# A change to a kernel

A Trainium2 kernel in raw Bass. Each change is traced through the code before it is run; then its result is given, and at the end why.

## The inputs

The reference program's inputs, by name, type and shape:

~~~text
x: float32 [16, 128, 256]
ctx_2048: float32 [16, 128, 256]
L0_attn_w_qkv: float32 [6144, 256]
L0_attn_w_o: float32 [256, 2048]
L0_xattn_Wq: float32 [128, 128]
L0_xattn_bq: float32 [128]
L0_xattn_Wk: float32 [128, 128]
L0_xattn_bk: float32 [128]
L0_xattn_Wv: float32 [128, 128]
L0_xattn_bv: float32 [128]
L0_xattn_Wo: float32 [128, 128]
L0_xattn_bo: float32 [128]
L0_ffn_gate_w: float32 [8, 256]
L0_ffn_shared_gate_w: float32 [1, 256]
L0_ffn_shared_gate_up_w: float32 [1408, 256]
L0_ffn_shared_down_w: float32 [256, 704]
L0_ffn_w13: float32 [8, 352, 256]
L0_ffn_w2: float32 [8, 256, 176]
L1_attn_Ws: float32 [256, 32]
L1_attn_Wa: float32 [256, 32]
L1_attn_Wo: float32 [256, 256]
L1_attn_bo: float32 [256]
L1_xattn_w: float32 [256]
L1_xattn_u: float32 [256]
L1_ffn_norm_w: float32 [256]
L1_ffn_gate_w: float32 [16, 256]
L1_ffn_gate_b: float32 [16]
L1_ffn_w1: float32 [16, 512, 256]
L1_ffn_b1: float32 [16, 512]
L1_ffn_w2: float32 [16, 256, 256]
L1_ffn_b2: float32 [16, 256]
~~~

## The kernel

This version passes the check below. Parts that the changes do not touch are left out, as marked.

~~~python
from contextlib import ExitStack
import concourse.bass as bass
import numpy as np
# ... lines 4 to 9 stand in the diff
P = 128
B = 16
D = 256
KC = D // P
H = 16
HD = 128
G = 4
HG = H // G
GW = HG * HD
WINDOW = 64
NEG = -3.0e38
EPS = 1e-5
def reached(eng, sem, count):
    if not isinstance(count, int) or count > 0:
        eng.wait_ge(sem, count)
class Room:
    def __init__(self, nc, stack, prefix, banks):
        self.nc, self.stack, self.prefix, self.banks = nc, stack, prefix, list(banks)
        self.taken = []
    def sb(self, name, shape, dt=F32):
        return self.stack.enter_context(self.nc.sbuf_tensor(f"{self.prefix}_{name}", shape, dt))
# ... lines 31 to 36 left out
    def sems(self, names):
        return [self.sem(n) for n in names.split()]
# ... lines 39 to 43 left out
class RowNorm:
# ... lines 45 to 68 left out
            m = self.nc.vector.bn_stats(self.all_moments[:, b], self.X[:, b * D:(b + 1) * D])
            m.then_inc(self.moments_ready, 1)
        self.in_loop = False
    def scalar_part(self, act):
        act.wait_ge(self.stats_ready, B)
        self.nc.scalar.activation(self.root[:], self.stats[:, :, 1], ACT.Sqrt,
                                  bias=self.eps[:]).then_inc(self.root_ready, 1)
    def vector_part(self, dve):
        nc = self.nc
        dve.wait_ge(self.moments_ready, B)
        for b in range(B):
            nc.vector.bn_aggr(self.stats[:, b], self.all_moments[:, b]).then_inc(self.stats_ready, 1)
        dve.wait_ge(self.root_ready, 1)
        nc.vector.reciprocal(self.rstd[:], self.root[:]).then_inc(self.rstd_ready, 1)
        dve.wait_ge(self.rstd_ready, 1)
        if self.in_loop:
            dve.wait_ge(self.kept, B)
        for b in range(B):
# ... lines 87 to 92 stand in the diff
    cos = room.sb("cos", [P, HD])
    sin = room.sb("sin", [P, HD])
    mask = room.sb("mask", [P, P])
    xin = room.sb("xin", [P, D])
    xT = room.sb("xT", [P, KC, P])
    t1 = room.sb("t1", [P, 2, GW])
    t2 = room.sb("t2", [P, 2, GW])
    qk = room.sb("qk", [P, 2, GW])
    qkT = room.sb("qkT", [P, 2, GW])
    v = room.sb("v", [P, G, GW])
    s = room.sb("s", [P, HG, P])
    p = room.sb("p", [P, HG, P])
    negmax = room.sb("negmax", [P, HG])
    total = room.sb("total", [P, HG])
    inverse = room.sb("inverse", [P, HG])
    pT = room.sb("pT", [P, HG, P])
    oT = room.sb("oT", [P, HG, P])
    norm = RowNorm(nc, room, X, eps)
    qkv_ps = [room.ps([P, GW]) for n in ("q_ps", "k_ps", "v_ps")]
    turn_ps = room.ps([P, GW])
    y_ps = room.ps([P, GW])
# ... lines 114 to 129 left out
    def sequences(eng, unit, tail):
        for g in range(G):
            unit(0, g)
        with eng.Fori(1, B - 1) as b:
# ... lines 134 to 137 left out
    def live(b, g, back=0):
        return not isinstance(b, int) or 0 <= b * G + g - back < B * G
    def has_next(b):
        return not isinstance(b, int) or b + 1 < B
    with nc.Block() as block:
# ... lines 143 to 166 left out
        def _(act):
# ... lines 168 to 173 left out
            def copy_xT(b):
                act.wait_ge(xT_done, b + 1)
                nc.scalar.copy(xT[:].rearrange("p c t -> p (c t)"), turn_ps[:, 0:D]).then_inc(xT_copied, 1)
            def unit(b, g):
                u = b * G + g
                if live(b, g, 1):
                    for i in range(2):
                        act.wait_ge(turned[i], u)
                        reached(act, s_made, u - 1)
                        nc.scalar.copy(qkT[:, i], turn_ps[:]).then_inc(copied[i], 1)
                if live(b, g, 2):
                    act.wait_ge(pT_made, u - 1)
                    reached(act, o_made, u - 2)
                    nc.scalar.copy(pT[:], pT_ps[:]).then_inc(pT_copied, 1)
                if live(b, g):
                    act.wait_ge(made[2], u + 1)
                    reached(act, o_made, u - 3)
                    nc.scalar.copy(v[:, g], qkv_ps[2][:]).then_inc(taken[2], 1)
# ... lines 192 to 200 left out
                if live(b, g, 2):
                    act.wait_ge(o_made, u - 1)
                    reached(act, wo_done, u - 2)
                    nc.scalar.copy(oT[:], o_ps[:]).then_inc(oT_copied, 1)
# ... lines 205 to 208 left out
        def _(pe):
            def turn(i, b, g):
                u = b * G + g
                pe.wait_ge(rotated[i], u)
                if i == 0:
                    reached(pe, copied[1], u - 1)
                    if g == 0 and has_next(b - 1 if isinstance(b, int) else b):
# ... lines 216 to 222 left out
            def project(i, b, g):
                u = b * G + g
                reached(pe, taken[i], u)
                if i == 0:
                    if g == 0:
                        pe.wait_ge(xT_copied, b + 1)
                    if isinstance(b, int) and b == 0:
# ... lines 230 to 239 left out
            def project_heads(b, g):
                u, gh = b * G + g, (g - 3) % G
                pe.wait_ge(oT_copied, u - 2)
                if isinstance(b, int) and u == 3:
# ... lines 244 to 246 left out
                for h in range(HG):
                    m = nc.tensor.matmul(y_ps[:, 0:D], oT[:, h], wo[:, gh * HG + h],
# ... lines 249 to 290 left out
        def _(dve):
            half = HD // 2
            def rotate(i, b, g):
# ... lines 294 to 300 left out
                nc.vector.tensor_tensor(c[:, :, 0:half], src[:, :, half:HD],
                                        sin[:, None, 0:half].to_broadcast([P, HG, half]), ALU.mult)
                nc.vector.tensor_tensor(c[:, :, half:HD], src[:, :, 0:half],
                                        sin[:, None, half:HD].to_broadcast([P, HG, half]),
                                        ALU.mult).then_inc(taken[i], 1)
            def unit(b, g):
# ... lines 307 to 316 left out
                if g == 2 and live(b, g, 6):
                    dve.wait_ge(wo_done, b * G)
                    nc.vector.tensor_tensor(norm.row[:], X[:, bass.ds((b - 1) * D, D)], y_ps[:, 0:D],
# ... lines 320 to 332 left out
def cross_attention(nc, room, A, X, ident, eps, ctx, ctx_loaded):
# ... lines 334 to 340 left out
    R = 4
# ... lines 342 to 379 left out
    def rounds(eng, work):
        for r in range(R - 1):
            work(r, r)
        with eng.Fori(R - 1, B - R, R) as r:
# ... lines 384 to 387 left out
    def exists(b):
        return not isinstance(b, int) or 0 <= b < B
    with nc.Block() as block:
        @block.sync
        def _(sp):
            def stack(b, j):
# ... lines 394 to 397 left out
                if isinstance(b, int) and b < R:
# ... lines 399 to 402 left out
                for n, m, k in RUNS:
                    rows = slice(n * FD, (n + m) * FD)
# ... lines 405 to 407 left out
            def work(r, j):
                if exists(r - 1):
                    sp.wait_ge(shift_ready, r)
                    for n in range(NPAR):
                        sp.dma_start(QS[(j - 1) % R][SHIFT + n:SHIFT + n + 1],
                                     shift[n * H:(n + 1) * H]).then_inc(shifted, 16)
                if exists(r + 1):
                    stack(r + 1, (j + 1) % R)
# ... lines 416 to 421 left out
        def _(pool):
            nc.gpsimd.memset(zero[:], 0.0).then_inc(zero_ready, 1)
            def split(b):
                pool.wait_ge(part0, b + 1)
                nc.gpsimd.tensor_tensor(rest[:], full[:], part[:, 0], ALU.subtract).then_inc(rest0, 1)
                pool.wait_ge(part1, b + 1)
                nc.gpsimd.tensor_tensor(part[:, 2], rest[:], part[:, 1], ALU.subtract).then_inc(part2, 1)
            def work(r, j):
                if isinstance(r, int) and r < R - 1:
                    for n in (0, 1) if r == 0 else (r + 1,):
                        nc.gpsimd.memset(V[n][:, :, :, FD + 1:VW], 0.0)
                        nc.gpsimd.memset(V[n][:, :, :, FD:FD + 1], 1.0).then_inc(v_cleared, 1)
                if exists(r):
                    reached(pool, v_made, r - 1)
                    nc.gpsimd.tensor_copy(cin[j % 2][:], ctx[:, bass.ds(r * D, D)]).then_inc(cin_ready, 1)
                if exists(r + 1):
                    split(r + 1)
# ... lines 439 to 442 left out
        def _(act):
            def take_qk(b):
# ... lines 445 to 451 left out
                nc.scalar.copy(part[:, 0], full[:]).then_inc(part0, 1)
            def second_part(b):
                act.wait_ge(rest0, b + 1)
                nc.scalar.copy(part[:, 1], rest[:]).then_inc(part1, 1)
            def work(r, j):
                for h in range(H):
# ... lines 458 to 461 left out
                    if h == 1 and exists(r - 3):
                        act.wait_ge(pv_done, H * (r - 2))
                        nc.scalar.copy(oT[:, 2:4], o_ps[1][:]).then_inc(oT_copied, 1)
# ... lines 465 to 468 left out
                    if h == 5 and exists(r - 1):
                        act.wait_ge(pair_turned, r)
                        reached(act, shifted, 32 * (r - 1))
                        nc.scalar.copy(shift[:], a_ps[0:NPAR * H, 1]).then_inc(shift_ready, 1)
# ... lines 473 to 476 left out
                    if h == 9 and exists(r - 2):
                        act.wait_ge(pv_done, H * (r - 2) + H // 2)
                        nc.scalar.copy(oT[:, 0:2], o_ps[0][:]).then_inc(oT_copied, 1)
                    if h == 13 and exists(r):
                        act.wait_ge(v_made, r + 1)
                        if isinstance(r, int) and r < R - 1:
                            act.wait_ge(v_cleared, r + 2)
                        nc.scalar.copy(V[j][:, :, :, 0:FD],
# ... lines 485 to 494 left out
        def _(pe):
# ... lines 496 to 499 left out
            def attend(r, i, h):
                if h == 0:
                    pe.wait_ge(v_ready, r - 1)
                if h % (H // 2) == 0:
                    half = 2 * h // H
                    reached(pe, oT_copied, 2 * (r - 3) + 1 + half)
# ... lines 506 to 511 left out
            def work(r, j):
                i = (j - 2) % R
                for h in range(H):
# ... lines 515 to 535 left out
                    if h == 3 and exists(r - 3):
# ... lines 537 to 544 left out
                        for c, to in enumerate((a_ps, b_ps)):
# ... lines 546 to 587 left out
        def _(dve):
# ... lines 589 to 598 left out
            def work(r, j):
                for g in range(H):
# ... lines 601 to 614 left out
                    if isinstance(r, int) and r == 0 and g in (0, 5, 10):
                        clear(g // 5 + 1)
                if exists(r):
# ... lines 618 to 622 left out
                    nc.vector.tensor_tensor(pair[:, :, 1], negmax[:], high[:],
                                            ALU.subtract).then_inc(pair_ready, 1)
# ... lines 625 to 631 left out
def ffn(nc, room, A, X, ident, eps):
    E, W, SW = 8, 176, 704
    GROUPS = [(e * W, W, e) for e in range(E)] + [(E * W + at, min(256, SW - at), E) for at in range(0, SW, 256)]
# ... lines 635 to 637 left out
    CHUNKS = list(range(0, INNER, P))
# ... lines 639 to 642 left out
    R = 2
# ... lines 644 to 663 left out
    up_ps = [room.ps([P, 512]) for j in range(3)]
    hT_ps = [room.ps([P, 4, P]) for j in range(2)]
    y_ps = room.ps([P, 512])
# ... lines 667 to 672 left out
    hT_made, hT_copied, down_done = room.sems("hT_made hT_copied down_done")
    r_made, r_taken, r_max, e_ready, r_inv, p_ready = room.sems("r_made r_taken r_max e_ready r_inv p_ready")
    best_ready, list_ready, left_ready, weight_ready = room.sems("best_ready list_ready left_ready weight_ready")
    def rounds(eng, work):
        for r in range(R):
            work(r, r)
        with eng.Fori(R, B - R - 1, R) as r:
# ... lines 680 to 683 left out
    def exists(b):
        return not isinstance(b, int) or 0 <= b < B
    with nc.Block() as block:
        @block.sync
        def _(sp):
            sp.dma_start(w_router[:], A["f_router"]).then_inc(w_loaded, 16)
            for k, (at, n, e) in enumerate(GROUPS):
                cols = slice(2 * at, 2 * (at + n))
                sp.dma_start(w_up[:, :, cols], A["f_up"][:, :, cols]).then_inc(up_loaded[k], 16)
# ... lines 693 to 695 left out
        def _(pool):
            def copy(b):
                reached(pool, x_turned, b)
                nc.gpsimd.tensor_copy(xin[:], X[:, bass.ds(b * D, D)]).then_inc(xin_ready, 1)
            def work(r, j):
                if exists(r + 1):
                    copy(r + 1)
            copy(0)
            rounds(pool, work)
        @block.scalar
        def _(act):
            def copy_xT(b, j):
                act.wait_ge(x_turned, b + 1)
                nc.scalar.copy(xT[j][:], x_ps[:, 0].rearrange("p (c t) -> p c t", c=KC)).then_inc(xT_copied, 1)
# ... lines 710 to 713 left out
            def work(r, j):
                for k in range(NG):
                    n = GROUPS[k][1]
                    if exists(r):
                        act.wait_ge(up_made, r * NG + k + 1)
                        reached(act, gate_ready, r * NG + LAST[k])
                        nc.scalar.activation(th[k % 3][:, 0:n], up_ps[k % 3][:, 0:n],
                                             ACT.Tanh, scale=0.5).then_inc(th_ready, 1)
                    if k < NB and exists(r - 1):
                        act.wait_ge(hT_made, (r - 1) * NB + k + 1)
                        reached(act, down_done, (r - 1) * NB + k - 1)
                        m = 4 if k < NB - 1 else 1
                        nc.scalar.copy(hT[k % 2][:, 0:m], hT_ps[k % 2][:, 0:m]).then_inc(hT_copied, 1)
                    if k == 7 and exists(r + 1):
                        copy_xT(r + 1, 1 - j)
                if exists(r + 1):
                    router_exp(r + 1)
# ... lines 731 to 735 left out
        def _(pe):
# ... lines 737 to 747 left out
            def down(b, k):
# ... lines 749 to 751 left out
                for n, c in enumerate(BUNDLES[k]):
                    m = nc.tensor.matmul(y_ps[:, 0:D], hT[k % 2][:, n], w_down[:, c],
                                         start=(c == 0), stop=(c == len(CHUNKS) - 1))
                m.then_inc(down_done, 1)
            def work(r, j):
                for k in range(NG):
                    if k < NB and exists(r - 1):
# ... lines 759 to 761 left out
                        for n, c in enumerate(BUNDLES[k]):
                            at = CHUNKS[c]
                            m = nc.tensor.transpose(hT_ps[k % 2][:, n], hid[:, at:at + P], ident[:])
                        m.then_inc(hT_made, 1)
                    if exists(r):
                        at, n, e = GROUPS[k]
                        reached(pe, h_ready, r * NG + LAST[k])
                        if isinstance(r, int) and r == 0:
                            pe.wait_ge(up_loaded[k], 16)
                        for c in range(KC):
                            m = nc.tensor.matmul(up_ps[k % 3][:, 0:2 * n], xT[j][:, c],
                                                 w_up[:, c, 2 * at:2 * (at + n)],
# ... lines 774 to 779 left out
                    if k == NG - 1 and isinstance(r, int) and r == 0:
# ... lines 781 to 789 left out
        def _(dve):
# ... lines 791 to 814 left out
            def work(r, j):
                for k in range(NG):
                    if exists(r):
                        at, n, e = GROUPS[k]
                        dve.wait_ge(th_ready, r * NG + k + 1)
                        nc.vector.scalar_tensor_tensor(gate[k % 2][:, 0:n], th[k % 3][:, 0:n], 1.0,
                                                       up_ps[k % 3][:, 0:n], ALU.add, ALU.mult).then_inc(gate_ready, 1)
                        dve.wait_ge(gate_ready, r * NG + k + 1)
                        if exists(r - 1):
                            dve.wait_ge(hT_made, (r - 1) * NB + 1 + (at + n - 1) // (4 * P))
                        nc.vector.scalar_tensor_tensor(hid[:, at:at + n], gate[k % 2][:, 0:n], weight[:, e:e + 1],
                                                       up_ps[k % 3][:, n:2 * n], ALU.mult, ALU.mult).then_inc(h_ready, 1)
                    if k == 8 and exists(r - 1):
                        dve.wait_ge(down_done, r * NB)
                        nc.vector.tensor_tensor(norm.row[:], X[:, bass.ds((r - 1) * D, D)], y_ps[:, 0:D],
                                                ALU.add).then_inc(norm.row_ready, 1)
                        norm.put(dve, r - 1)
                if exists(r + 1):
                    route(r + 1)
# ... lines 834 to 839 left out
def low_rank_attention(nc, room, A, X, ident, eps):
    RANK = 32
    SCALE = float(1.0 / np.sqrt(np.float32(RANK)))
    R = 4
# ... lines 844 to 864 left out
    y_ps = room.ps([P, 512])
# ... lines 866 to 872 left out
    def rounds(eng, work, last):
# ... lines 874 to 876 left out
        with eng.Fori(n, B - R + 1, R) as r:
# ... lines 878 to 881 left out
    def exists(b):
        return not isinstance(b, int) or 0 <= b < B
    with nc.Block() as block:
# ... lines 885 to 893 left out
            def work(r, j):
                if exists(r):
                    reached(pool, norm.row_ready, r - 5)
                    reached(pool, o_made, r - R + 1)
                    nc.gpsimd.tensor_copy(xin[j][:], X[:, bass.ds(r * D, D)]).then_inc(xin_ready, 1)
                if exists(r - 2):
                    if not exists(r):
                        pool.wait_ge(norm.row_ready, r - 5)
                    nc.gpsimd.tensor_tensor(xb[(j - 2) % R][:], X[:, bass.ds((r - 2) * D, D)], bo[:],
                                            ALU.add).then_inc(xb_ready, 1)
# ... lines 904 to 906 left out
        def _(act):
            def work(r, j):
                i, k = j % 2, (j - 1) % 2
                if exists(r - 1):
                    act.wait_ge(sa_made, r)
                    reached(act, s_made, r - 2)
                    nc.scalar.copy(sa[k][:], sa_ps[0:RANK, 0:2 * P].rearrange("p (c t) -> p c t", c=2)).then_inc(sa_copied, 1)
                if exists(r - 3):
                    act.wait_ge(o_made, r - 2)
                    reached(act, y_made, r - 4)
                    nc.scalar.copy(oT[k][:], o_ps[:, 0:D].rearrange("p (c t) -> p c t", c=KC)).then_inc(oT_copied, 1)
                if exists(r):
                    act.wait_ge(x_turned, r + 1)
                    reached(act, sa_made, r - 1)
                    nc.scalar.copy(xT[i][:], x_ps[:, 0:D].rearrange("p (c t) -> p c t", c=KC)).then_inc(xT_copied, 1)
                if exists(r - 2):
                    act.wait_ge(pT_made, r - 1)
                    reached(act, o_made, r - 3)
                    nc.scalar.copy(pT[i][:], pT_ps[:, 0:P]).then_inc(pT_copied, 1)
# ... lines 926 to 933 left out
        def _(pe):
            def work(r, j):
# ... lines 936 to 950 left out
                if exists(r - 3):
                    pe.wait_ge(oT_copied, r - 2)
                    reached(pe, norm.row_ready, r - 3)
                    for c in range(KC):
                        m = nc.tensor.matmul(y_ps[:, 0:D], oT[k][:, c], wo[:, c],
# ... lines 956 to 975 left out
        def _(dve):
            def work(r, j):
                k = (j - 1) % 2
                if exists(r - 1):
                    dve.wait_ge(s_made, r)
                    reached(dve, e_ready, r - 2)
                    nc.vector.scalar_tensor_tensor(sc[k][:], s_ps[:, 0:P], SCALE, mask[:], ALU.mult,
                                                   ALU.add).then_inc(s_taken, 1)
                    dve.wait_ge(s_taken, r)
                    nc.vector.tensor_reduce(negmax[k][:], sc[k][:], AX.X, ALU.max, negate=True).then_inc(max_ready, 1)
                if exists(r - 3):
                    dve.wait_ge(y_made, r - 2)
                    dve.wait_ge(xb_ready, r - 2)
                    nc.vector.tensor_tensor(norm.row[:], xb[(j - 3) % R][:], y_ps[:, 0:D], ALU.add).then_inc(norm.row_ready, 1)
                    norm.put(dve, r - 3)
                if exists(r - 1):
                    dve.wait_ge(e_ready, r)
                    nc.vector.reciprocal(inverse[:], total[k][:]).then_inc(inv_ready, 1)
                    dve.wait_ge(inv_ready, r)
                    nc.vector.tensor_scalar(p[k][:], p[k][:], inverse[:], None, ALU.mult).then_inc(p_ready, 1)
# ... lines 996 to 998 left out
def wkv(nc, room, A, X, ident, eps):
    BG = 4
# ... lines 1001 to 1029 left out
    y_ps = [room.ps([P, BG, P]) for j in range(2)]
# ... lines 1031 to 1037 left out
    def rounds(eng, work):
        for r in range(4):
            work(r, r % 2, r // 2)
        with eng.Fori(2, NG) as g:
# ... lines 1042 to 1045 left out
    def exists(u):
        return not isinstance(u, int) or 0 <= u < U
# ... lines 1048 to 1051 left out
    with nc.Block() as block:
        @block.sync
        def _(sp):
            def work(r, c, g):
                if exists(r):
                    reached(sp, turned, r - 1)
                    sp.dma_start(vin[c][:], part(A["ctx"], g, c)).then_inc(v_loaded[c], 16)
# ... lines 1059 to 1063 left out
        def _(pool):
            def work(r, c, g):
                if exists(r):
                    reached(pool, turned, r - 1)
                    nc.gpsimd.tensor_copy(xin[c][:], part(X, g, c)).then_inc(xin_ready, 1)
                i = 1 - c
                if exists(r - 1):
                    pool.wait_ge(ex_ready, r)
                    reached(pool, p_ready, r - 1)
                    nc.gpsimd.tensor_tensor(ev[:, :, 1:], ex[i][:, ENTER, :, 1:], v[i][:], ALU.mult).then_inc(ev_ready, 1)
                    reached(pool, num_ready, r - 1)
                    nc.gpsimd.tensor_tensor(enter[:], ex[i][:, NEW, :, 1:], v[i][:], ALU.mult).then_inc(enter_ready, 1)
                    pool.wait_ge(q_ready, r)
                    nc.gpsimd.tensor_tensor(den1[:], ex[i][:, OLD, :, 1:], qs[:, :, 0:P], ALU.mult).then_inc(den1_ready, 1)
                    pool.wait_ge(den1_ready, r)
                    reached(pool, inv_ready, r - 1)
                    nc.gpsimd.tensor_tensor(den[:], den1[:], ex[i][:, NEW, :, 1:], ALU.add).then_inc(den_ready, 1)
                if exists(r):
                    pool.wait_ge(o_ready, r + 1)
                    reached(pool, ex_ready, r - 1)
                    nc.gpsimd.tensor_tensor(arg[c][:, ENTER], k[c][:, :, 1:], o[c][:, :, 1:], ALU.subtract)
                    pool.wait_ge(no_ready, r + 1)
                    nc.gpsimd.tensor_tensor(arg[c][:, OLD], o[c][:, :, 0:P], no[:], ALU.subtract).then_inc(arg_pool, 1)
# ... lines 1087 to 1095 left out
        def _(act):
            def work(r, c, g):
                if exists(r):
                    act.wait_ge(turned, r + 1)
                    reached(act, den_ready, r - 1)
                    nc.scalar.copy(k[c][:, :, 1:], k_ps[c][:])
                    nc.scalar.copy(v[c][:], v_ps[c][:]).then_inc(kv_copied, 1)
                    act.wait_ge(arg_dve, r + 1)
                    act.wait_ge(arg_pool, r + 1)
                    reached(act, num_ready, r - 1)
                    nc.scalar.activation(ex[c][:, :, :, 1:].rearrange("p k b t -> p (k b) t"),
                                         arg[c][:].rearrange("p k b t -> p (k b) t"), ACT.Exp).then_inc(ex_ready, 1)
# ... lines 1108 to 1111 left out
        def _(pe):
            def work(r, c, g):
                if exists(r):
                    pe.wait_ge(xin_ready, r + 1)
                    pe.wait_ge(v_loaded[c], 16 * (g + 1))
                    reached(pe, kv_copied, r - 1)
                    for n in range(BG):
                        nc.tensor.transpose(k_ps[c][:, n], xin[c][:, n], ident[:])
                        m = nc.tensor.transpose(v_ps[c][:, n], vin[c][:, n], ident[:])
                    m.then_inc(turned, 1)
                if exists(r - 2):
                    pe.wait_ge(y_ready, r - 1)
                    reached(pe, added, r - 3)
                    for n in range(BG):
                        m = nc.tensor.transpose(y_ps[c][:, n], y[c][:, n], ident[:])
                    m.then_inc(y_turned, 1)
            rounds(pe, work)
        @block.vector
        def _(dve):
            def work(r, c, g):
                if exists(r):
# ... lines 1133 to 1142 left out
                    nc.vector.scalar_tensor_tensor(arg[c][:, CARRY], o[c][:, :, 0:P], w, o[c][:, :, 1:], ALU.add,
                                                   ALU.subtract)
                    dve.wait_ge(no_ready, r + 1)
                    nc.vector.scalar_tensor_tensor(arg[c][:, NEW], k[c][:, :, 1:], u, no[:], ALU.add,
                                                   ALU.subtract).then_inc(arg_dve, 1)
# ... lines 1148 to 1167 left out
                if exists(r - 2):
                    dve.wait_ge(y_turned, r - 1)
                    nc.vector.tensor_tensor(part(X, g - 1, c), part(X, g - 1, c), y_ps[c][:], ALU.add).then_inc(added, 1)
# ... lines 1171 to 1176 left out
                                        ALU.add).then_inc(ready, 1)
            dve.wait_ge(ready, 2 * KC)
            rounds(dve, work)
            norm.all_rows(dve, added, U)
            norm.vector_part(dve)
def mixture(nc, room, A, X, ident, eps):
    E, I, TOP = 16, 256, 4
    IC = I // P
    LIMIT, ALPHA = 7.0, 1.702
    PAD = E + 8 - TOP
    NT = 512
    TT = B * P // NT
    TB = NT // P
    R = 2
    norm_w = room.sb("norm_w", [P, KC])
    w_gate = room.sb("w_gate", [P, KC, E])
    b_gate = room.sb("b_gate", [P, E])
    b2 = room.sb("b2", [E, D])
# ... lines 1195 to 1206 stand in the diff
    left = room.sb("left", [P, PAD])
    negmax = [room.sb(f"negmax{j}", [P, 1]) for j in range(R)]
    chosen = [room.sb(f"chosen{j}", [P, E]) for j in range(R)]
    expd = [room.sb(f"expd{j}", [P, E]) for j in range(R)]
    kept = room.sb("kept", [P, E])
    total = room.sb("total", [P, 1])
    inverse = room.sb("inverse", [P, 1])
    gates1 = [room.sb(f"gates1_{j}", [P, E]) for j in range(R)]
    gates = room.sb("gates", [P, B * E])
    gT = [room.sb(f"gT{j}", [E, P]) for j in range(R)]
    a = [room.sb(f"a{j}", [P, NT]) for j in range(2)]
    sg = [room.sb(f"sg{j}", [P, NT]) for j in range(2)]
# ... lines 1219 to 1224 stand in the diff
    x_ps, l_ps, g_ps, b_ps = up_ps[0][0], up_ps[0][1], up_ps[1][0], up_ps[1][1]
    w_loaded, filled, squared, rms_ready, scale_ready = room.sems("w_loaded filled squared rms_ready scale_ready")
    w1_loaded = room.sems("w1_loaded0 w1_loaded1")
    w2_loaded = room.sems("w2_loaded0 w2_loaded1")
    tin_ready, t_turned, t_copied, t_kept = room.sems("tin_ready t_turned t_copied t_kept")
    l_made, l_ready, best_ready, list_ready, left_ready = room.sems("l_made l_ready best_ready list_ready left_ready")
    nm_ready, chosen_ready, e_ready, kept_ready, total_ready, inv_ready, g_ready, g_kept = room.sems(
        "nm_ready chosen_ready e_ready kept_ready total_ready inv_ready g_ready g_kept")
# ... lines 1233 to 1238 stand in the diff
            work(r, r % R)
        with eng.Fori(4, B - 1, R) as r:
            for j in range(R):
                work(r + j, j)
        for r in range(B, B + 4):
            work(r, r % R)
    def exists(b):
        return not isinstance(b, int) or 0 <= b < B
    U = E * TT
    def experts(eng, work):
        for e in range(R):
            for tt in range(TT):
                work(e, tt, e)
        with eng.Fori(R, E - 1, R) as e:
            for j in range(R):
# ... lines 1254 to 1259 stand in the diff
        @block.sync
        def _(sp):
            def load(e, j):
                sp.dma_start(w1[j][:].rearrange("p c i h n -> p (c i h n)"),
                             A["m_w1"][bass.ds(e, 1)].rearrange("o p n -> (o p) n")).then_inc(w1_loaded[j], 16)
                sp.dma_start(w2[j][:].rearrange("p c n -> p (c n)"),
                             A["m_w2"][bass.ds(e, 1)].rearrange("o p n -> (o p) n")).then_inc(w2_loaded[j], 16)
            for dst, name in ((norm_w, "m_norm"), (w_gate, "m_gate"), (b2, "m_b2"), (b1, "m_b1")):
                sp.dma_start(dst[:], A[name]).then_inc(w_loaded, 16)
            sp.dma_start(b_gate[:], A["m_bgate"].partition_broadcast(P)).then_inc(w_loaded, 16)
            for e in range(R):
# ... lines 1271 to 1277 stand in the diff
                sp.wait_ge(w2_loaded[j], 16 * E // R)
        @block.gpsimd
        def _(pool):
            def work(r, j):
                if exists(r - 1):
                    pool.wait_ge(t_copied, r)
                    for c in range(KC):
                        m = nc.gpsimd.tensor_copy(tT[:, bass.ds((r - 1) * P + c * B * P, P)], tT1[1 - j][:, c])
                    m.then_inc(t_kept, 1)
# ... lines 1287 to 1292 stand in the diff
                    for ic in range(IC):
# ... lines 1294 to 1300 stand in the diff
            def work(r, j):
                if exists(r - 1):
                    act.wait_ge(t_turned, r)
                    reached(act, t_kept, r - 2)
                    reached(act, l_made, r - 2)
                    for c in range(KC):
                        m = nc.scalar.mul(tT1[1 - j][:, c], x_ps[:, c * P:(c + 1) * P], norm_w[:, c:c + 1])
                    m.then_inc(t_copied, 1)
                if exists(r - 2):
                    act.wait_ge(chosen_ready, r - 1)
                    reached(act, kept_ready, r - 3)
                    nc.scalar.activation(expd[j][:], logits[j][:, 0:E], ACT.Exp, bias=negmax[j][:]).then_inc(e_ready, 1)
                if exists(r - 3):
# ... lines 1314 to 1319 stand in the diff
                    for ic in range(IC):
# ... lines 1321 to 1326 stand in the diff
            m.then_inc(squared, 1)
            act.wait_ge(squared, 1)
# ... lines 1329 to 1334 stand in the diff
        def _(pe):
            def work(r, j):
                if exists(r - 3):
                    pe.wait_ge(g_ready, r - 2)
                    reached(pe, g_copied, r - 3)
                    nc.tensor.transpose(g_ps[0:E, 0:P], gates1[1 - j][:], ident[:]).then_inc(g_turned, 1)
                if exists(r - 1):
                    pe.wait_ge(t_copied, r)
                    reached(pe, l_ready, r - 1)
                    for c in range(KC):
                        m = nc.tensor.matmul(l_ps[:, 0:E], tT1[1 - j][:, c], w_gate[:, c],
                                             start=(c == 0), stop=(c == KC - 1))
                    m.then_inc(l_made, 1)
                if exists(r):
                    pe.wait_ge(tin_ready, r + 1)
                    reached(pe, t_copied, r)
                    for c in range(KC):
                        m = nc.tensor.transpose(x_ps[:, c * P:(c + 1) * P], tin[j][:, c * P:(c + 1) * P], ident[:])
                    m.then_inc(t_turned, 1)
                if exists(r - 3):
                    pe.wait_ge(g_copied, r - 2)
                    reached(pe, b2_added, r - 3)
                    nc.tensor.matmul(b_ps[:, 0:D], gT[1 - j][:], b2[:], start=True, stop=True).then_inc(b2_made, 1)
            def unit(e, tt, j):
# ... lines 1359 to 1389 stand in the diff
            pe.wait_ge(t_kept, B)
            pe.wait_ge(b2_added, B)
            experts(pe, unit)
        @block.vector
        def _(dve):
            def work(r, j):
                if exists(r):
                    reached(dve, t_turned, r - 1)
                    nc.vector.tensor_scalar(tin[j][:], X[:, bass.ds(r * D, D)], scale[:, bass.ds(r, 1)], None,
                                            ALU.mult).then_inc(tin_ready, 1)
                if exists(r - 3):
                    dve.wait_ge(b2_made, r - 2)
                    row = X[:, bass.ds((r - 3) * D, D)]
                    nc.vector.scalar_tensor_tensor(row, row, 2.0, b_ps[:, 0:D], ALU.mult,
                                                   ALU.add).then_inc(b2_added, 1)
                if exists(r - 2):
                    dve.wait_ge(e_ready, r - 1)
                    nc.vector.tensor_tensor(kept[:], expd[j][:], chosen[j][:], ALU.mult).then_inc(kept_ready, 1)
# ... lines 1408 to 1427 left out
                    nc.vector.match_replace(left[:], places[:], logits[i][:], NEG).then_inc(left_ready, 1)
                    dve.wait_ge(left_ready, r)
                    nc.vector.tensor_tensor(chosen[i][:], left[:, 0:E], logits[i][:, 0:E],
                                            ALU.not_equal).then_inc(chosen_ready, 1)
            def unit(e, tt, j):
                u = e * TT + tt
                if live(e, tt):
                    for ic in range(IC):
                        n = u * IC + ic
                        dve.wait_ge(up_made, 2 * n + 1)
                        reached(dve, ag_ready, n - 1)
                        nc.vector.tensor_scalar(a[ic][:], up_ps[ic][0][:], b1[:, bass.ds(e, 1), 0, ic],
                                                LIMIT, ALU.add, ALU.min).then_inc(a_ready, 1)
                        dve.wait_ge(up_made, 2 * n + 2)
                        reached(dve, act_ready, n - 1)
                        nc.vector.tensor_scalar(bb[ic][:], up_ps[ic][1][:], b1[:, bass.ds(e, 1), 1, ic],
                                                LIMIT + 1.0, ALU.add, ALU.min).then_inc(b_ready, 1)
                    dve.wait_ge(b_ready, (u + 1) * IC)
# ... lines 1446 to 1452 stand in the diff
                    v = (tt - 1) % 2
                    dve.wait_ge(down_done, u)
                    for n in range(TB):
                        at = (tt - 1) % TT * TB + n
                        eb = e if tt else e - 1
                        row = X[:, at * D:(at + 1) * D]
                        m = nc.vector.scalar_tensor_tensor(row, y_ps[v][n // 2][:, n % 2],
                                                           gates[:, bass.ds(at * E + eb, 1)], row, ALU.mult, ALU.add)
                    m.then_inc(y_added, 1)
            for j in range(R):
                nc.vector.memset(logits[j][:], NEG)
            dve.wait_ge(rms_ready, 1)
            nc.vector.reciprocal(scale[:], rms[:]).then_inc(scale_ready, 1)
            dve.wait_ge(scale_ready, 1)
            dve.wait_ge(w_loaded, 80)
            nc.vector.tensor_scalar(b1[:, :, 1], b1[:, :, 1], 1.0, None, ALU.add).then_inc(filled, 1)
            dve.wait_ge(filled, 1)
# ... lines 1470 to 1475 stand in the diff
def rotary_tables():
    f = np.float32
    inv = (f(1.0) / np.power(f(10000.0), np.arange(0, HD, 2, dtype=f) / f(HD))).astype(f)
    ang = np.arange(P, dtype=f)[:, None] * inv[None, :]
    c, s = np.cos(ang).astype(f), np.sin(ang).astype(f)
    return np.concatenate([c, c], -1), np.concatenate([-s, s], -1)
def band_mask(window):
    i, j = np.arange(P)[:, None], np.arange(P)[None, :]
    return np.where((j <= i) & (j > i - window), 0.0, NEG).astype(np.float32)
def by_feature(w, name):
    if name in "vo":
        return w
    return w.reshape(H, P // H, -1).transpose(1, 0, 2).reshape(w.shape)
def lay_out(t):
    c = np.ascontiguousarray
    t = {k: np.asarray(v) for k, v in t.items()}
    cos, sin = rotary_tables()
    up = [w for w in t["L0_ffn_w13"]]
    g, u = np.split(t["L0_ffn_shared_gate_up_w"], 2)
    for at in range(0, len(g), 256):
        up += [g[at:at + 256], u[at:at + 256]]
# ... lines 1497 to 1525 left out
        room = Room(nc, outer, "all", banks)
# ... lines 1527 to 1571 left out
~~~

## The check

Each version is built for the chip and then run in the instruction-level simulator with its race detector on. The run must end, and the outputs must be finite and agree with the reference within bounds. A version can fail by a data race, a semaphore race, a deadlock, NaN or inf, wrong values, a read of memory that it has not written, or a refusal by the build. The simulator fills memory that was never written with NaN and refuses most reads of bytes that still belong to an earlier tile. The race detector takes semaphore waits and drains, with what follows from them, as order. Queue order serves between TensorE's matmuls and transposes, except in the row-tile case below; on another engine it does not order a compute instruction's write after an earlier compute instruction's read, whatever the distance. It also counts as data races, when nothing orders them, two engines on one PSUM bank and 32-partition quadrant, reads included; two matmuls from different row tiles of one tiling mode into one bank and quadrant; and two Pool instructions in which different Q7 cores both read or both write the same 16 partitions, the cores being counted from each operand's start partition. A wait on an engine's compute instruction covers its earlier compute instructions. Most reads of SBUF or PSUM bytes last written under another tensor's name are refused, padding included.

## Change 1, to the kernel above

~~~diff
--- before.py
+++ after.py
@@ -4,6 +4,7 @@
 from concourse import mybir
 F32 = mybir.dt.float32
 BF16 = mybir.dt.bfloat16
+F32R = mybir.dt.float32r
 ALU = mybir.AluOpType
 ACT = mybir.ActivationFunctionType
 AX = mybir.AxisListType
@@ -87,6 +88,11 @@
             row = self.X[:, b * D:(b + 1) * D]
             nc.vector.tensor_scalar(row, row, self.stats[:, b, 0:1], self.rstd[:, b:b + 1],
                                     ALU.subtract, ALU.mult).then_inc(self.normed, 1)
+def split_product(nc, out, stationary, moving, start, stop):
+    (s_hi, s_lo), (m_hi, m_lo) = stationary, moving
+    nc.tensor.matmul(out, s_hi, m_hi, start=start, stop=False)
+    nc.tensor.matmul(out, s_hi, m_lo, start=False, stop=False)
+    return nc.tensor.matmul(out, s_lo, m_hi, start=False, stop=stop)
 def self_attention(nc, room, A, X, ident, eps, ctx, ctx_loaded):
     wqkv = room.sb("wqkv", [P, KC, G, 3, GW])
     wo = room.sb("wo", [P, H, D])
@@ -1195,12 +1201,15 @@
     b1 = room.sb("b1", [P, E, 2, IC])
     w1 = [room.sb(f"w1_{j}", [P, KC, IC, 2, P]) for j in range(R)]
     w2 = [room.sb(f"w2_{j}", [P, IC, D]) for j in range(R)]
+    w1_hi, w1_lo = ([room.sb(f"w1_{n}{j}", [P, KC, IC, 2, P], F32R) for j in range(R)] for n in ("hi", "lo"))
+    w2_hi, w2_lo = ([room.sb(f"w2_{n}{j}", [P, IC, D], F32R) for j in range(R)] for n in ("hi", "lo"))
     ss = room.sb("ss", [P, B])
     rms = room.sb("rms", [P, B])
     scale = room.sb("scale", [P, B])
     tin = [room.sb(f"tin{j}", [P, D]) for j in range(R)]
     tT1 = [room.sb(f"tT1_{j}", [P, KC, P]) for j in range(R)]
     tT = room.sb("tT", [P, KC * B * P])
+    tT_hi, tT_lo = (room.sb(f"tT_{n}", [P, KC * B * P], F32R) for n in ("hi", "lo"))
     logits = [room.sb(f"logits{j}", [P, PAD]) for j in range(R)]
     best = room.sb("best", [P, 8])
     places = room.sb("places", [P, 8])
@@ -1219,6 +1228,7 @@
     ag = [room.sb(f"ag{j}", [P, NT]) for j in range(2)]
     bb = [room.sb(f"bb{j}", [P, NT]) for j in range(2)]
     act_ = [room.sb(f"act{j}", [P, IC, NT]) for j in range(2)]
+    act_hi, act_lo = ([room.sb(f"act_{n}{j}", [P, IC, NT], F32R) for j in range(2)] for n in ("hi", "lo"))
     norm = RowNorm(nc, room, X, eps)
     up_ps = [[room.ps([P, NT]) for h in range(2)] for ic in range(IC)]
     y_ps = [[room.ps([P, 2, D]) for h in range(2)] for j in range(2)]
@@ -1233,6 +1243,7 @@
     g_turned, g_copied, b2_made, b2_added = room.sems("g_turned g_copied b2_made b2_added")
     up_made, a_ready, b_ready, sg_ready, ag_ready, act_ready = room.sems(
         "up_made a_ready b_ready sg_ready ag_ready act_ready")
+    t_hi, t_lo, w_hi, w_lo, a_hi, a_lo = room.sems("t_hi t_lo w_hi w_lo a_hi a_lo")
     down_done, y_added = room.sems("down_done y_added")
     def prologue(eng, work):
         for r in range(4):
@@ -1254,6 +1265,10 @@
                 for tt in range(TT):
                     work(e + j, tt, j)
         work(E, 0, 0)
+    def loads(e, j):
+        return 16 * (e // R + 1) if isinstance(e, int) else (e - j) * (16 // R) + 16
+    def following(e, j):
+        return None if isinstance(e, int) and e + 1 >= E else (e + 1, 1 - j)
     def live(e, tt, back=0):
         return not isinstance(e, int) or 0 <= e * TT + tt - back < U
     with nc.Block() as block:
@@ -1271,7 +1286,7 @@
                 load(e, e)
             with sp.Fori(R, E - 1, R) as e:
                 for j in range(R):
-                    sp.wait_ge(down_done, (e + j - 1) * TT)
+                    sp.wait_ge(w_lo, 2 * (e + j - 1))
                     load(e + j, j)
             for j in range(R):
                 sp.wait_ge(w1_loaded[j], 16 * E // R)
@@ -1287,6 +1302,10 @@
                 if exists(r - 3):
                     pool.wait_ge(g_ready, r - 2)
                     nc.gpsimd.tensor_copy(gates[:, bass.ds((r - 3) * E, E)], gates1[1 - j][:]).then_inc(g_kept, 1)
+            def split_weights(e, j):
+                for n, (raw, hi, lo) in enumerate(((w1, w1_hi, w1_lo), (w2, w2_hi, w2_lo))):
+                    pool.wait_ge(w_hi, 2 * e + n + 1)
+                    nc.gpsimd.tensor_tensor(lo[j][:], raw[j][:], hi[j][:].bitcast(F32), ALU.subtract).then_inc(w_lo, 1)
             def unit(e, tt, j):
                 if live(e, tt):
                     u = (e * TT + tt) * IC
@@ -1294,7 +1313,14 @@
                         pool.wait_ge(sg_ready, u + ic + 1)
                         reached(pool, act_ready, u + ic - 1)
                         nc.gpsimd.tensor_tensor(ag[ic][:], a[ic][:], sg[ic][:], ALU.mult).then_inc(ag_ready, 1)
+                    for ic in range(IC):
+                        pool.wait_ge(a_hi, u + ic + 1)
+                        nc.gpsimd.tensor_tensor(act_lo[tt % 2][:, ic], act_[tt % 2][:, ic],
+                                                act_hi[tt % 2][:, ic].bitcast(F32), ALU.subtract).then_inc(a_lo, 1)
+                    if tt == 1 and following(e, j):
+                        split_weights(*following(e, j))
             prologue(pool, work)
+            split_weights(0, 0)
             experts(pool, unit)
         @block.scalar
         def _(act):
@@ -1314,6 +1340,11 @@
                     act.wait_ge(g_turned, r - 2)
                     reached(act, b2_made, r - 4)
                     nc.scalar.copy(gT[1 - j][:], g_ps[0:E, 0:P]).then_inc(g_copied, 1)
+            def split_weights(e, j):
+                for n, (raw, hi, loaded) in enumerate(((w1, w1_hi, w1_loaded), (w2, w2_hi, w2_loaded))):
+                    act.wait_ge(loaded[j], loads(e, j))
+                    reached(act, down_done, (e - 1) * TT)
+                    nc.scalar.copy(hi[j][:], raw[j][:]).then_inc(w_hi, 1)
             def unit(e, tt, j):
                 if live(e, tt):
                     u = (e * TT + tt) * IC
@@ -1321,6 +1352,12 @@
                         act.wait_ge(a_ready, u + ic + 1)
                         reached(act, ag_ready, u + ic - 1)
                         nc.scalar.activation(sg[ic][:], a[ic][:], ACT.Sigmoid, scale=ALPHA).then_inc(sg_ready, 1)
+                    for ic in range(IC):
+                        act.wait_ge(act_ready, u + ic + 1)
+                        reached(act, down_done, e * TT + tt - 1)
+                        nc.scalar.copy(act_hi[tt % 2][:, ic], act_[tt % 2][:, ic]).then_inc(a_hi, 1)
+                    if tt == 1 and following(e, j):
+                        split_weights(*following(e, j))
             for b in range(B):
                 m = nc.scalar.activation(tT[:, b * D:(b + 1) * D], X[:, b * D:(b + 1) * D], ACT.Square,
                                          accum_out=ss[:, b:b + 1])
@@ -1329,6 +1366,11 @@
             nc.scalar.activation(rms[:], ss[:], ACT.Sqrt, scale=1.0 / D, bias=eps[:]).then_inc(rms_ready, 1)
             act.wait_ge(w_loaded, 80)
             prologue(act, work)
+            act.wait_ge(t_kept, B)
+            for n in range(KC * TT):
+                at = (n % KC * TT + n // KC) * NT
+                nc.scalar.copy(tT_hi[:, at:at + NT], tT[:, at:at + NT]).then_inc(t_hi, 1)
+            split_weights(0, 0)
             experts(act, unit)
             norm.scalar_part(act)
         @block.tensor
@@ -1359,31 +1401,28 @@
                 u = e * TT + tt
                 if live(e, tt):
                     if tt == 0:
-                        half = e // R + 1 if isinstance(e, int) else None
-                        if half is not None:
-                            pe.wait_ge(w1_loaded[j], 16 * half)
-                            pe.wait_ge(w2_loaded[j], 16 * half)
-                        else:
-                            pe.wait_ge(w1_loaded[j], (e - j) * 8 + 16)
-                            pe.wait_ge(w2_loaded[j], (e - j) * 8 + 16)
+                        pe.wait_ge(w_lo, 2 * (e + 1))
+                    if isinstance(e, int) and e == 0:
+                        pe.wait_ge(t_lo, (tt + 1) * KC)
                     for ic in range(IC):
-                        reached(pe, b_ready, u * IC + ic - IC + 1)
-                        reached(pe, a_ready, u * IC + ic - IC + 1)
+                        reached(pe, b_ready, (u - 1) * IC + ic + 1)
+                        reached(pe, a_ready, (u - 1) * IC + ic + 1)
                         for h in range(2):
                             for c in range(KC):
-                                m = nc.tensor.matmul(up_ps[ic][h][:], w1[j][:, c, ic, h],
-                                                     tT[:, c * B * P + tt * NT:c * B * P + (tt + 1) * NT],
-                                                     start=(c == 0), stop=(c == KC - 1))
+                                at = c * B * P + tt * NT
+                                m = split_product(nc, up_ps[ic][h][:], (w1_hi[j][:, c, ic, h], w1_lo[j][:, c, ic, h]),
+                                                  (tT_hi[:, at:at + NT], tT_lo[:, at:at + NT]), c == 0, c == KC - 1)
                             m.then_inc(up_made, 1)
                 if live(e, tt, 1):
                     i = j if tt else 1 - j
                     v = (tt - 1) % 2
-                    pe.wait_ge(act_ready, u * IC)
+                    pe.wait_ge(a_lo, u * IC)
                     reached(pe, y_added, u - 2)
                     for n in range(TB):
                         for c in range(IC):
-                            m = nc.tensor.matmul(y_ps[v][n // 2][:, n % 2], act_[v][:, c, n * P:(n + 1) * P], w2[i][:, c],
-                                                 start=(c == 0), stop=(c == IC - 1))
+                            cols = slice(n * P, (n + 1) * P)
+                            m = split_product(nc, y_ps[v][n // 2][:, n % 2], (act_hi[v][:, c, cols], act_lo[v][:, c, cols]),
+                                              (w2_hi[i][:, c], w2_lo[i][:, c]), c == 0, c == IC - 1)
                     m.then_inc(down_done, 1)
             pe.wait_ge(w_loaded, 80)
             prologue(pe, work)
@@ -1446,7 +1485,7 @@
                     for ic in range(IC):
                         n = u * IC + ic
                         dve.wait_ge(ag_ready, n + 1)
-                        reached(dve, down_done, u - 1)
+                        reached(dve, a_lo, (u - 1) * IC)
                         nc.vector.scalar_tensor_tensor(act_[tt % 2][:, ic], bb[ic][:], 1.0 - LIMIT, ag[ic][:],
                                                        ALU.max, ALU.mult).then_inc(act_ready, 1)
                 if live(e, tt, 1):
@@ -1470,6 +1509,11 @@
             prologue(dve, work)
             dve.wait_ge(b2_added, B)
             dve.wait_ge(g_kept, B)
+            for n in range(KC * TT):
+                at = (n % KC * TT + n // KC) * NT
+                dve.wait_ge(t_hi, n + 1)
+                nc.vector.tensor_tensor(tT_lo[:, at:at + NT], tT[:, at:at + NT], tT_hi[:, at:at + NT].bitcast(F32),
+                                        ALU.subtract).then_inc(t_lo, 1)
             experts(dve, unit)
             norm.all_rows(dve, y_added, U)
             norm.vector_part(dve)
~~~

### Trace

1. The hunks in order.
- Header: the `F32R` alias.
- `split_product`: three matmuls into one output (hi·hi, hi·lo, lo·hi).
- Buffers: `w1_hi/lo`, `w2_hi/lo` (two slots each), `tT_hi/lo`, `act_hi/lo` (two slots each), all float32r in SBUF.
- Semaphores: `t_hi t_lo w_hi w_lo a_hi a_lo`.
- Helpers: `loads(e, j)` and `following(e, j)`.
- Sync: the reload wait moves from `down_done` to `w_lo`.
- Pool: `split_weights`, `act_lo`, and a split of the next expert at `tt == 1`.
- Act: `split_weights`, `act_hi`, `tT_hi`, and the same split at `tt == 1`.
- PE: waits on `w_lo`, `t_lo`, `a_lo`; matmuls become split products.
- DVE: `act_` reuse waits `a_lo`; `tT_lo` is made before `experts`.

2. Space. The additions per partition are 4·4096 for w1, 4·2048 for w2, 2·16384 for tT, 4·4096 for act: 73,728 bytes. The printed older mixture buffers are w1 8192, w2 4096, tT 16384, a/sg/ag/bb 16384, act_ 8192, tin and tT1 4096, and small ones. With X at 16384 the sum is near 150 KiB, and the Trainium skill gives about 208 KiB usable. Room remains for ctx and the norm buffers. No PSUM is added.

3. Do the tT chunks match their readers? `at = (n % KC * TT + n // KC) * NT`: n=0 gives 0, n=1 gives 2048, n=2 gives 512, n=7 gives 3584. PE reads `c * B * P + tt * NT`; for tt=0 that is 0 and 2048, which are chunks 0 and 1, and it waits `t_lo` for 2. For tt=3 it waits for 8. DVE waits `t_hi` for n+1 before each subtraction, and Act waits `t_kept` for B before its first copy, so Pool's writes of `tT` are ordered for both. `t_lo` at n+1 implies `t_hi` at n+1, so PE's read of `tT_hi` is covered too.

4. Are act_ slots reused safely? At u=2 DVE waits `a_lo` for 2, which covers unit 0: Pool has read act_[0], and Pool had waited `a_hi`, so Act has read it as well. Act writes act_hi[0] at u=2 after `down_done` reaches 1, so unit 0's down matmuls are over. Pool writes act_lo[0] at u=2 after `a_hi` reaches 5, which follows that same Act wait. At u=32 the numbers are 62 and 31, of the same form. The waits on `a_lo` and `down_done` cover both directions.

5. Weight slots on the early trips. Act's split(0) waits `w1_loaded[0]` and `w2_loaded[0]` for 16, and `down_done` for a negative count, which `reached` drops. Pool then waits `w_hi` for 1 and 2. Split(1) comes at (0, tt=1) with loads(1,1)=16. Split(2) comes at (1, tt=1) with loads(2,0)=32 and `down_done` 4: expert 0's down work has finished, so hi[0] may be overwritten. Sync reloads slot 0 for expert 2 after `w_lo` reaches 2, which is Pool's second subtraction of expert 0, itself after Act's copies. The raw slot is free by then.

6. Can the split at tt=1 of expert 1 hold up what it waits for? It needs `down_done` 4, the down of u=3, which PE runs in unit u=4 after up(4) and `a_lo` 8. Act and Pool have passed u=4 and u=3 there, and Act is after its `a_hi` copies of u=5. PE's up(4) needs `a_ready` and `b_ready` of u=3 and `w_lo` 4, which split(1) provided at u=1. There is no cycle.

7. A middle trip, loop e=6, j=1: the argument is expert 7, and `following(7, 1)` gives (8, 0). Then loads(8, 0) = 8·8+16 = 80, which is 5 loads into slot 0 (experts 0, 2, 4, 6, 8). That agrees with the sync loop.

8. The last trip. `with eng.Fori(R, E - 1, R) as e` with bounds 2, 15, 2 runs e = 2, 4, ..., 14. Its body does `work(e + j, tt, j)`, so expert 15 is handled inside the loop by e=14, j=1, and only `work(E, 0, 0)` follows. The end is not peeled off as a Python integer.

9. Does `following` stop at the end? It reads `return None if isinstance(e, int) and e + 1 >= E else (e + 1, 1 - j)`. Inside the loop the expert is a loop-register expression, and this kernel's own helpers treat such a value as `not isinstance(e, int)`. So the None branch can never be taken there. It can be taken only for an int e of 15 or more, and the int calls are e=0, e=1 and E. At E, `live(E, 0)` is 64 < 64, false, and tt is 0, so that call splits nothing. For the j=1 body the traced code therefore always contains `split_weights(e + 1, 0)`, and on the final trip this means expert 16.

10. What does that call wait for? On Act, `act.wait_ge(loaded[j], loads(e, j))` with j=0 and value (16 − 0)·8 + 16 = 144. Sync loads slot 0 for experts 0, 2, ..., 14: eight loads at 16 each, so `w1_loaded[0]` ends at 128. Sync's own closing wait `sp.wait_ge(w2_loaded[j], 16 * E // R)` is 128 too. No printed load for expert 16 exists; the sync loop stops at e + j = 15.

11. Could another increment lift it to 144? `w1_loaded[0]` is incremented only by `load(e, j)` with j=0, and every call is printed. Act blocks at (15, tt=1), after the a_hi copies of u=61. Pool likewise blocks at `pool.wait_ge(w_hi, 2 * e + n + 1)`, which is 33, while Act has made only 32.

12. Consequences. Act never reaches tt=2 of expert 15, so `sg_ready` stops at 124. DVE waits `ag_ready` for 125 at u=62, PE cannot get `a_lo` for 126, and `norm.scalar_part` is never issued. All these engines stay blocked.

13. Does anything fail earlier? Accumulation: `start` is set only on the first of the three matmuls with c == 0, and `stop` on the last of c == KC − 1. Groups sharing a y_ps bank (`n % 2`) run one after another on disjoint columns, so a later group's clear does not disturb a finished sum. The operands are SBUF float32r written by Act, Pool and DVE; Pool touches no PSUM. `bitcast(F32)` keeps the element size. The Trainium skill does not say what the builder asks of float32r operands beyond that; no printed line points to a refusal.

14. Weighing. Slot reuse, chunk order and PSUM groups close on the printed waits. One fault is certain on every schedule: at the last trip of the expert loop, the unguarded `following` makes Act wait for 144 on a semaphore that stops at 128, with Pool waiting for 33 of 32. The forecast is a hang near the end of the mixture layer; a build refusal over float32r is a small remaining possibility.

Verdict before the run: it deadlocks (chance of passing: 3 in 100).

### Result

The version deadlocked.

~~~text
DeadlockException: Deadlock detected!
simulate(): machine quiescent with 6 timeline(s) still parked — deadlock:
  The program has branches, so an instruction said to be still to come may never run.
  Core 0: ACT is stuck at I-8975 (EventSemaphore, just before kernel.py:1347): F_w1_loaded0 (Sem117) is 128 and must be >= 144. Everything found on this core that adds to it has run; SP I-8214 (DMACopy, kernel.py:1278) is the last in program order.
  Core 0: DVE is stuck at I-10996 (EventSemaphore, just before kernel.py:1489): F_ag_ready (Sem146) is 124 and must be >= 125. PL I-8429 (TensorTensor, kernel.py:1315) adds 1 on each pass of its loop, and PL is stuck in that loop at I-8558; 15 more instructions would add to it.
  Core 0: PL is stuck at I-8558 (TensorTensor, kernel.py:1308): F_w_hi (Sem150) is 32 and must be >= 33. ACT I-8872 (TensorCopy, kernel.py:1347) adds 1 on each pass of its loop, and ACT is stuck in that loop at I-8975; 3 more instructions would add to it.
  Core 0: SP is stuck at I-11174 (EventSemaphore): barrier_Pool_Activation_PE_DVE_SP_release (Sem97) is 0 and must be >= 1. PL I-11177 (EventSemaphore, just before kernel.py:44) would add 4, but comes 24 instructions after I-8558, where PL is stuck; 2 more instructions would add to it.
  Core 0: PE is stuck at I-10034 (EventSemaphore, just before kernel.py:93): F_a_lo (Sem153) is 124 and must be >= 126. PL I-8436 (TensorTensor, kernel.py:1318) adds 1 on each pass of its loop, and PL is stuck in that loop at I-8558; 15 more instructions would add to it.
~~~

## Trying a fix

Steps 8 to 11 found it. `ACT` waits for 144 on `F_w1_loaded0` at 128, and `PL` for 33 on `F_w_hi` at 32: expert 16's split. Peeling experts 14 and 15 as integers lets `following` return None. The sixth parked timeline is not printed.

~~~diff
--- before.py
+++ after.py
@@ -1261,8 +1261,11 @@
             for tt in range(TT):
                 work(e, tt, e)
-        with eng.Fori(R, E - 1, R) as e:
+        with eng.Fori(R, E - R - 1, R) as e:
             for j in range(R):
                 for tt in range(TT):
                     work(e + j, tt, j)
+        for e in range(E - R, E):
+            for tt in range(TT):
+                work(e, tt, e % R)
         work(E, 0, 0)
     def loads(e, j):
~~~

The loop now runs e = 2 to 12, and its last body splits expert 14 with a wait for 128. Integer expert 14 splits 15, also at 128, and 15 splits nothing; `w_hi` and `w_lo` end at 32. Slots stay e % 2, and the sync loop already loads experts 14 and 15. No buffer is added, only unrolled instructions. The remaining risk is a fault past the old stop, chiefly the accuracy of the float32r products. Chance of passing: 90 in 100.

The patched version passed the check.

The run confirms that the patched version passes the whole check, float32r accuracy included; it was not run on a chip. The patch cures the fault: the request for expert 16 is no longer traced. No split, early preparation or overlap is given up; experts 14 and 15 only become unrolled code. Another place to mend, not run here, is the call site: each expert's own weights could be split at the start of its `tt == 0` unit, in place of the separate `split_weights(0, 0)`, at the cost of that early preparation. The call would have to come before that unit's other waits on Act and Pool, because PE makes nothing for the unit until it has `w_lo` for the expert.

## Why change 1 failed

The deciding rule comes from the code: a wait above the total that is ever added never ends, and a guard on `isinstance(e, int)` is inert for a loop value. Before the change PE waited only for the current expert's loads, so no engine looked past the last expert. A chip would hang too; the Trainium skill's page on hangs names unsatisfiable semaphore waits as a cause (not run on a chip).

The trace in hindsight. Steps 9 and 10 decided it, and they hold. Steps 11 and 12 recount correctly against the message, and so do the 73,728 added bytes of step 2.

The result settles the doubt in step 13 about a build refusal over float32r operands: the program was built and ran into the last expert. The patched version keeps those operands and passes. The trace named no second fault, and the passing run shows none past the old stop.

To carry over. When a change adds prefetch of the next item inside a hardware loop, check whether its end guard tests a Python int: on a loop value the guard is inert, so compute the last trip's wait and compare it with the total of all increments.
